# A change to a kernel

A Trainium2 kernel in raw Bass. Each change is traced through the code before it is run; then its result is given, and at the end why.

## The inputs

The reference program's inputs, by name, type and shape:

~~~text
x: float32 [32, 100, 256]
ctx_2048: float32 [32, 1444, 256]
mask_BxS2_ik0: int32 [32, 1444]
g_xattn: float32 [1]
g_ffn: float32 [1]
L0_xattn_Wq: float32 [256, 256]
L0_xattn_bq: float32 [256]
L0_xattn_Wk: float32 [256, 256]
L0_xattn_bk: float32 [256]
L0_xattn_Wv: float32 [256, 256]
L0_xattn_bv: float32 [256]
L0_xattn_Wo: float32 [256, 256]
L0_xattn_bo: float32 [256]
L0_xattn_ln_gamma: float32 [256]
L0_xattn_ln_beta: float32 [256]
L0_xattn_residual_scale: float32 []
L0_ffn_w1: float32 [704, 256]
L0_ffn_w2: float32 [704, 256]
L0_ffn_w3: float32 [256, 704]
~~~

## The kernel

This version passes the check below. Parts that the changes do not touch are left out, as marked.

~~~python
from contextlib import ExitStack
import math
import numpy as np
import concourse.bass as bass
from concourse import mybir
class Batch:
    def __init__(self, n, pair, par, base=0):
        self.n, self.pair, self.par, self.base = n, pair, par, base
        self.row = n - base
    def plus(self, d):
        return Batch(self.n + d, self.pair + (self.par + d) // 2, (self.par + d) % 2, self.base)
class Steps:
    def __init__(self, *names):
        self.names = names
    def after(self, batch, name):
        return batch.n * len(self.names) + (self.names.index(name) + 1)
    def after_row(self, batch, name):
        return batch.row * len(self.names) + (self.names.index(name) + 1)
def whole(n, base=0):
    return Batch(base + n, (base + n) // 2, n % 2, base)
def flamingo_block(nc, x, ctxT, maskT, g_xattn, g_ffn, wqT, bq, wkT, bk, wvT, bv, woT, bo,
# ... lines 22 to 25 left out
    NB, S, H = x.shape
    T = ctxT.shape[2]
    F = w1T.shape[1]
    P = 128
    KT = H // P
    HD = 16
    QR = 32
    NQ = P // QR
    NG = NB * S // P
    RING = 2 * P
    NPR = KT * NQ
    PW = 2 * S
    NT = -(-T // P)
    TT = -(-T // NT)
    TL = [min(TT, T - n * TT) for n in range(NT)]
    NCH = 3
    TPC = NT // NCH
    CW = TPC * TT
    CL = [sum(TL[TPC * u:TPC * (u + 1)]) for u in range(NCH)]
    STEPS = 2
    SPB = 4
# ... lines 47 to 54 left out
    FH = F // 2
# ... lines 56 to 68 left out
    with es:
        def sb(name, shape, dt=f32):
            return es.enter_context(nc.sbuf_tensor(name, shape, dt))
        def bank(name):
            return es.enter_context(nc.psum_tensor(name, [P, 512], f32))
        def sem(name):
            return es.enter_context(nc.semaphore(name))
        identf, identb = sb("identf", [P, P]), sb("identb", [P, P], bf16)
        ones = sb("ones", [P, P])
        submask = sb("submask", [P, 2])
        wq, wo = sb("wq", [P, KT, H]), sb("wo", [P, KT, H])
# ... lines 80 to 97 left out
        x_in = [sb(f"x_in{i}", [S, H]) for i in range(2)]
        x_res = [sb(f"x_res{i}", [P, H]) for i in range(2)]
        xn = sb("xn", [S, H])
# ... lines 101 to 107 stand in the diff
        q_st = [sb(f"q_st{i}", [3 * QR, NQ, KT, PW], f32r) for i in range(2)]
        c_in = [sb(f"c_in{i}", [P, KT, CW]) for i in range(2)]
        c_hi = [sb(f"c_hi{i}", [P, KT, CW], f32r) for i in range(2)]
        c_lo = [sb(f"c_lo{i}", [P, KT, CW], f32r) for i in range(2)]
# ... lines 112 to 118 stand in the diff
        zs = zt
        dl = sb("dl", [P, H])
# ... lines 121 to 143 left out
        mb = bank("mb")
        pvb = bank("pvb")
        mb16 = mb[:, :].bitcast(bf16)
        s_wk, s_wq, s_wv = sem("s_wk"), sem("s_wq"), sem("s_wv")
        s_bias, s_gates, s_rows = sem("s_bias"), sem("s_gates"), sem("s_rows")
        s_w, s_w3, s_mask = sem("s_w"), sem("s_w3"), sem("s_mask")
        s_setp, s_setv = sem("s_setp"), sem("s_setv")
        s_seta, s_sett = sem("s_seta"), sem("s_sett")
        waited, waited_pool, waited_sp = sem("waited"), sem("waited_pool"), sem("waited_sp")
        x_loaded = [sem(f"x_loaded{i}") for i in range(2)]
        c_loaded = [sem(f"c_loaded{i}") for i in range(2)]
        q_stacked = [sem(f"q_stacked{i}") for i in range(2)]
        k_stacked_last = sem("k_stacked_last")
        k_stacked = [sem(f"k_stacked{u}") for u in range(NCH)]
        stored = sem("stored")
        res_loaded = [sem(f"res_loaded{i}") for i in range(2)]
        pool_res, dve_att = sem("pool_res"), sem("dve_att")
        odd_known, care_known = sem("odd_known"), sem("care_known")
        care_c, care_k, care_v = sem("care_c"), sem("care_k"), sem("care_v")
# ... lines 163 to 174 stand in the diff
        KE = Steps(*(f"{u}{o}" for u in range(NCH) for o in range(KT)))
# ... lines 176 to 185 stand in the diff
                    "ha0", "hb0", "ha1", "hb1", "hmax", "hinv", "hs", "hround", "hq", "cy")
        D_P = Steps("r", "rstd2", "ct", "cu")
        D_T = Steps("delta", "x2T", "g0", "u0", "g1", "u1", "hT", "y")
        D_A = Steps("x2T", "t0", "g0", "u0", "t1", "g1", "u1", "hT")
# ... lines 190 to 206 left out
        def e_slot(b, n):
            return (NT * b.par + n) % NE
# ... lines 209 to 214 stand in the diff
                return None
            return whole(g, NG if b.base else 0)
        def res_count(g):
            return 16 * (g.row // 2 + 1 + ((NG + 1 - g.row % 2) // 2 if g.base else 0))
# ... lines 219 to 243 left out
        def _(sp):
            def load_x(b):
                sp.dma_start(x_in[b.par][:, :], x[bass.ds(b.row, 1), :, :].rearrange("o s h -> (o s) h")
                             ).then_inc(x_loaded[b.par], 16)
            def load_c(b, u):
                slot, _n = c_slot(b, u)
                src = ctxT[bass.ds(b.row, 1), :, u * CW:u * CW + CL[u]]
                sp.dma_start(c_in[slot][:, :, 0:CL[u]], src.rearrange("o (k p) t -> p (o k) t", p=P)
                             ).then_inc(c_loaded[slot], 16)
            def stack_k(b, u, quads=range(NQ)):
                slot, _n = c_slot(b, u)
                sp.wait_ge(k_lo_done, KE.after(b, f"{u}{KT - 1}"))
                if not (isinstance(b.n, int) and b.n == 0 and u < NKS):
# ... lines 257 to 259 left out
                    sp.wait_ge(sc_ready, SCORE.after(ob, STEPS * TPC * (ou + 1) - 1))
# ... lines 261 to 265 left out
            def store(g):
                sp.wait_ge(result_done, g.n + 1)
                sp.dma_start(out_rows[P * g.row:P * (g.row + 1), :], y_out[:, :]).then_inc(stored, 16)
            def load_res(g):
                if g.row >= 2:
                    sp.wait_ge(dve_post, D_V.after(g.plus(-2), "x1"))
                elif g.base:
                    sp.wait_ge(dve_post, D_V.after(whole(NG - 1), "x1"))
                sp.dma_start(x_res[g.par][:, :], x_rows[P * g.row:P * (g.row + 1), :]).then_inc(res_loaded[g.par], 16)
            load_x(whole(0))
            sp.dma_start(wk, wkT.rearrange("(k p) n -> p k n", p=P)).then_inc(s_wk, 16)
            load_c(whole(0), 0)
            load_c(whole(0), 1)
            for dst, src in ((gb_row[:, 0:H], gamma), (gb_row[:, H:2 * H], beta), (bo_row, bo), (bv_row, bv)):
                sp.dma_start(dst, src.rearrange("(o n) -> o n", o=1)).then_inc(s_rows, 16)
            sp.dma_start(wo[:, :, :], woT.rearrange("(k p) n -> p k n", p=P)).then_inc(s_rows, 16)
            def load_mask():
                sp.wait_ge(s_setp, SETP["zero"])
                sp.dma_start(m_in[:, 0:NT - 1, :], maskT[0:(NT - 1) * TT, :].rearrange("(n p) b -> p n b", p=TT)
                             ).then_inc(s_mask, 16)
                sp.dma_start(m_in[0:TL[-1], NT - 1, :], maskT[(NT - 1) * TT:T, :]).then_inc(s_mask, 16)
            def load_first_weights():
                for k in range(KT):
                    sp.dma_start(w1s[k], w1T[k * P:(k + 1) * P, :]).then_inc(s_w, 16)
                for k in range(KT):
                    sp.dma_start(w2s[k], w2T[k * P:(k + 1) * P, :]).then_inc(s_w, 16)
            def load_third_weights():
                w3v = w3s.rearrange("p (k n) -> p k n", k=FT)
                sp.dma_start(w3v[:, 0:FT - 1, :], w3T[0:(FT - 1) * P, :].rearrange("(k p) n -> p k n", p=P)).then_inc(s_w3, 16)
                sp.dma_start(w3v[0:FL, FT - 1, :], w3T[(FT - 1) * P:F, :]).then_inc(s_w3, 16)
            def batch(b, own, nxt, nxt2, last_quads=range(NQ)):
                if own:
# ... lines 298 to 306 stand in the diff
                    sp.wait_ge(split_done, SPLIT.after(b.plus(1), "lo0"))
                    load_c(b.plus(1), 2)
                if full_group(b.plus(-2)):
                    store(full_group(b.plus(-2)))
# ... lines 311 to 313 left out
                if nxt2:
                    sp.wait_ge(split_done, SPLIT.after(b.plus(1), "lo1"))
# ... lines 316 to 318 left out
                if nxt2:
                    sp.wait_ge(split_done, SPLIT.after(b.plus(1), "lo2"))
                    load_c(b.plus(2), 1)
            def passes(base):
# ... lines 323 to 326 left out
                load_x(whole(1, base))
                sp.wait_ge(split_done, SPLIT.after(whole(0, base), "lo0"))
# ... lines 329 to 334 stand in the diff
                sp.wait_ge(split_done, SPLIT.after(whole(0, base), "lo2"))
                load_c(whole(1, base), 1)
                for n in range(NB - 2):
# ... lines 338 to 343 left out
                sp.wait_ge(stored, 16 * (last.n + 1))
# ... lines 345 to 347 left out
        def _(pool):
# ... lines 349 to 354 left out
            pool.wait_ge(s_setp, SETP["fill"])
# ... lines 356 to 362 stand in the diff
                pool.sem_inc(waited_pool, 1)
            def mask_of(b):
                pool.wait_ge(s_setv, SETV["hi_all"])
                if b.n >= 2:
# ... lines 367 to 373 stand in the diff
            def residual(g):
                pool.wait_ge(res_loaded[g.par], res_count(g))
                if not g.base and g.row == 0:
# ... lines 377 to 380 left out
            def delta_rstd(b):
                pool.wait_ge(dve_post, D_V.after(b, "var"))
                nc.gpsimd.tensor_tensor(d_r[:, :], d_ve[:, :], minus_half[:, :], ALU.pow).then_inc(pool_post, 1)
            def x1_rstd(b):
                pool.wait_ge(dve_post, D_V.after(b, "var2"))
                nc.gpsimd.tensor_tensor(d_rstd[:, :], d_ve[:, :], minus_half[:, :], ALU.pow).then_inc(pool_post, 1)
            def ffn_factors(b):
                pool.wait_ge(dve_post, D_V.after(b, "ainv"))
                nc.gpsimd.tensor_tensor(tiny[:, 4:5], tiny[:, 3:4], k_tanh[:, :], ALU.mult).then_inc(pool_post, 1)
                pool.wait_ge(pool_post, D_P.after(b, "ct"))
                alone()
# ... lines 392 to 398 stand in the diff
                        nc.gpsimd.dma_start(
                            q_st[b.par][QR * part:QR * (part + 1), j, :, :].bitcast(f32),
                            src[QR * j:QR * (j + 1), :, :, :].rearrange("p k a s -> p k (a s)").bitcast(f32)
# ... lines 402 to 413 left out
            def batch(b, nxt, nxt2=True):
                gd = full_group(b.plus(-1))
                for n in range(NT):
# ... lines 417 to 427 left out
                    if n == 8 and nxt:
# ... lines 429 to 436 stand in the diff
                    nc.gpsimd.memset(big_neg, -INF_TO).then_inc(care_known, 1)
                x_rstd_of(whole(0, base))
# ... lines 439 to 444 stand in the diff
                batch(whole(NB - 1, base), False, False)
                last = full_group(whole(NB - 1, base))
# ... lines 447 to 452 left out
        def _(act):
            act.dma_start(wq[:, :, :], wqT.rearrange("(k p) n -> p k n", p=P)).then_inc(s_wq, 16)
            for i, src in enumerate((g_xattn, g_ffn, res_scale)):
                act.dma_start(scal_row[:, i:i + 1], src.rearrange("(o n) -> o n", o=1)).then_inc(s_gates, 16)
# ... lines 457 to 468 left out
            def value_weights():
                act.wait_ge(s_wv, 16)
                nc.scalar.activation(wv_hi[:, :, :], wv, ACT.Copy).then_inc(s_seta, 1)
            def stack_first(b):
                act.wait_ge(k_lo_done, KE.after(b, f"0{KT - 1}"))
                for j in range(NQ // 2, NQ):
                    for part, src in enumerate((k_hi, k_hi, k_lo)):
                        act.dma_start(k_st[0][QR * part:QR * (part + 1), j, :, 0:CL[0]].bitcast(f32),
                                      src[0][QR * j:QR * (j + 1), :, 0:CL[0]].bitcast(f32)).then_inc(k_stacked[0], 16)
# ... lines 478 to 488 left out
            def exps(b, n, k):
# ... lines 490 to 493 left out
                nc.scalar.activation(e_sb[e_slot(b, n)][0:TL[n], k * SW:(k + 1) * SW].rearrange("p (o c) -> p o c", o=2),
                                     sc[q % NSC][0:TL[n], :, 0:2 * PW],
                                     ACT.Exp, scale=HD ** -0.5).then_inc(exp_done, 1)
            def k_head(b, u, o):
                slot, n = c_slot(b, u)
                act.wait_ge(pe_ctx, CTX.after(b, f"k{u}{o}"))
# ... lines 500 to 503 left out
                nc.scalar.activation(k_hi[slot][:, o, 0:CL[u]], cb[o][:, 0:CL[u]], ACT.Identity,
                                     bias=bk_c[:, o:o + 1]).then_inc(k_hi_done, 1)
            def v_out(b, u, i):
                n = TPC * u + 2 * i
                act.wait_ge(pe_ctx, CTX.after(b, f"v{u}{i}"))
# ... lines 509 to 521 stand in the diff
                u, r = divmod(w, 4)
                if r < 2:
                    k_head(b, u, r)
# ... lines 525 to 541 stand in the diff
                                     ).then_inc(act_post, 1)
            def h_turned(b):
                act.wait_ge(pe_post, D_T.after(b, "hT"))
                nc.scalar.activation(hT[:, :, :], mb16[:, 0:FT * P].rearrange("p (k s) -> p k s", k=FT), ACT.Copy
                                     ).then_inc(act_post, 1)
            def ffn_gate(b, i, mb=mb):
                act.wait_ge(pe_post, D_T.after(b, f"g{i}"))
                act.wait_ge(pool_post, D_P.after(b, "cu"))
                cols = slice(i * FH, (i + 1) * FH)
                nc.scalar.activation(th[:, cols], mb[:, 0:FH], ACT.Tanh, scale=tiny[:, 4:5]).then_inc(act_post, 1)
                nc.scalar.activation(gs[:, cols], mb[:, 0:FH], ACT.Copy).then_inc(act_post, 1)
            def ffn_up(b, i, mb=mb):
                cols = slice(i * FH, (i + 1) * FH)
                act.wait_ge(pe_post, D_T.after(b, f"u{i}"))
                nc.scalar.activation(us[:, cols], mb[:, 0:FH], ACT.Copy, scale=tiny[:, 5:6]).then_inc(act_post, 1)
            def batch(b, own, nxt):
                c, gd, ge = b.plus(1), full_group(b.plus(-1)), full_group(b.plus(-2))
                for n in range(NT):
                    if n < ITEM + 1 and own:
                        ctx_item(b, n - (ITEM + 1) + NT)
                    if n >= ITEM + 1 and nxt:
                        ctx_item(c, n - (ITEM + 1))
# ... lines 564 to 573 stand in the diff
                        ffn_up(gd, n - 9)
                    if gd and n in (8, 9):
                        ffn_gate(gd, n - 8)
                    if not b.base and (b.row, n) in PREPARED:
                        for i in range(2):
                            magnitudes(2 * PREPARED.index((b.row, n)) + i)
                    exps(b, n, 1)
            def passes(base):
                x_turned(whole(0, base))
# ... lines 583 to 589 stand in the diff
                    ctx_item(whole(0, base), w)
                    if w == 1 and not base:
# ... lines 592 to 608 left out
        def _(dve):
            done = []
            def sv(name, ins):
                done.append(name)
                ins.then_inc(s_setv, 1)
# ... lines 614 to 618 left out
            def guard(t, signal, steps, b, step):
# ... lines 620 to 630 left out
                V.scalar_tensor_tensor(t, t, 0.0, pos, ALU.min, ALU.add).then_inc(signal, 1)
# ... lines 632 to 637 left out
                wait("put_lt")
            def v_guard(b, u, i):
# ... lines 640 to 646 stand in the diff
                        guard(t, care_v, GUARD_V, b, f"{n}{a}")
                        V.tensor_tensor(t, t, bias, ALU.subtract).then_inc(care_v, 1)
            def split_head(b, u):
# ... lines 650 to 652 left out
                if not (isinstance(b.n, int) and 3 * b.n + u < 2):
                    pu, pb = (u - 2) % NCH, (b if u == 2 else b.plus(-1))
                    dve.wait_ge(pe_ctx, CTX.after(pb, f"v{pu}1"))
# ... lines 656 to 660 left out
            def split_rest(b, u):
                slot, _n = c_slot(b, u)
                w = CL[u]
                dve.wait_ge(split_done, SPLIT.after(b, f"hi{u}"))
                V.tensor_tensor(c_lo[slot][:, :, 0:w], c_in[slot][:, :, 0:w], c_hi[slot][:, :, 0:w].bitcast(f32),
                                ALU.subtract).then_inc(split_done, 1)
            def watched(b, i, rows_=P):
                return watch[0:rows_, bass.ds(b.row, 1), i:i + 1].rearrange("p b i -> p (b i)")
            def k_rest(b, u, o):
# ... lines 670 to 672 left out
                if b.base:
                    for i, p in enumerate(pieces):
                        cols = slice(p.start, min(p.stop, w))
                        t = g_k[:, 0:cols.stop - cols.start]
                        hi, lo = k_hi[slot][:, o, cols], k_lo[slot][:, o, cols]
                        V.tensor_scalar(t, cb[o][:, cols], bk_c[:, o:o + 1], None, ALU.add).then_inc(care_k, 1)
                        dve.wait_ge(care_k, GUARD_K.after_row(b, f"{u}{o}{i}sum"))
                        guard(t, care_k, GUARD_K, b, f"{u}{o}{i}")
                        V.tensor_copy(hi, t).then_inc(care_k, 1)
                        dve.wait_ge(care_k, GUARD_K.after_row(b, f"{u}{o}{i}hi"))
                        V.tensor_tensor(lo, t, hi.bitcast(f32), ALU.subtract).then_inc(care_k, 1)
                        dve.wait_ge(care_k, GUARD_K.after_row(b, f"{u}{o}{i}lo"))
                    dve.sem_inc(k_lo_done, 1)
                    return
                V.scalar_tensor_tensor(k_lo[slot][:, o, 0:w], cb[o][:, 0:w], bk_c[:, o:o + 1],
                                       k_hi[slot][:, o, 0:w].bitcast(f32), ALU.add, ALU.subtract,
                                       accum_out=watched(b, KT * u + o)).then_inc(k_lo_done, 1)
# ... lines 690 to 700 stand in the diff
                xi = x_in[b.par]
                dve.wait_ge(x_loaded[b.par], 16 * (b.pair + 1))
                xv(V.bn_stats(stat[:, :], xi[:, :]))
            def x_aggr(b):
                x_wait(b, "stats")
                alone()
                xv(V.bn_aggr(mv[:, :], stat[:, :]))
# ... lines 708 to 714 stand in the diff
                    dve.wait_ge(care_x, GUARD_X.after_row(b, "norm"))
                    guard(xn[:, :], care_x, GUARD_X, b, "")
                    dve.sem_inc(dve_x, 1)
# ... lines 718 to 738 stand in the diff
            def d_wait(b, name):
                dve.wait_ge(dve_post, D_V.after(b, name))
            def av(ins):
                ins.then_inc(dve_att, 1)
            def a_wait(b, name):
                dve.wait_ge(dve_att, A_V.after(b, name))
            def attention_read(b):
                dve.wait_ge(pv_done, TILE.after(b, NT - 1))
# ... lines 747 to 766 left out
            def delta_out(b):
                dve.wait_ge(pe_post, D_T.after(b, "delta"))
                if b.base:
                    V.tensor_tensor(dl[:, :], mb[:, 0:H], bo_t[:, :], ALU.add).then_inc(care_d, 1)
                    dve.wait_ge(care_d, GUARD_D.after_row(b, "sum"))
                    guard(dl[:, :], care_d, GUARD_D, b, "")
                    dve.sem_inc(dve_post, 1)
# ... lines 774 to 819 left out
            def hidden_gate(b, i):
                cols = slice(i * FH, (i + 1) * FH)
                dve.wait_ge(act_post, D_A.after(b, f"g{i}"))
                dv(V.scalar_tensor_tensor(th[:, cols], th[:, cols], 1.0, gs[:, cols], ALU.add, ALU.mult))
            def hidden_up(b, i):
                cols = slice(i * FH, (i + 1) * FH)
# ... lines 826 to 843 left out
            def result(b):
                dve.wait_ge(pe_post, D_T.after(b, "y"))
# ... lines 846 to 849 left out
                if b.base:
# ... lines 851 to 853 left out
                    V.tensor_scalar(y_out[:, :], y_out[:, :], tiny[:, 11:12], None, ALU.add).then_inc(result_done, 1)
                else:
                    y.then_inc(result_done, 1)
            def batch(b, nxt, prev, nxt2=True, own=True):
                c, d = b.plus(1), b.plus(-1)
                gd, ge = full_group(d), full_group(b.plus(-2))
                for n in range(NT):
# ... lines 861 to 868 left out
                    if nxt and n == 6:
                        q_head(c)
                    if prev:
                        if n == 2:
# ... lines 873 to 880 stand in the diff
                        clip(b, n - 1)
                    elif prev:
                        clip(d, NT - 1)
                    if nxt and n == 6:
# ... lines 885 to 891 left out
                    if ge and n == 0:
                        for step in (h_scale, h_round, h_quant):
                            step(ge)
                    if not b.base and b.row == 1:
                        if n in (3, 4, 5, 6, 7, 8):
                            for k in range(KT):
# ... lines 898 to 906 stand in the diff
                            sums_inverse(d)
# ... lines 908 to 927 left out
            b0 = whole(0)
# ... lines 929 to 936 left out
            sv("submask", V.tensor_reduce(submask[:, :], identf[:, :].rearrange("p (j a d) -> p a j d", a=2, d=HD),
                                          AX.XY, ALU.add))
# ... lines 939 to 1002 left out
            def passes(base):
# ... lines 1004 to 1042 left out
                if not base:
# ... lines 1044 to 1048 left out
                    V.tensor_reduce(odd[:, :], seen, AX.X, ALU.add).then_inc(odd_known, 1)
# ... lines 1050 to 1065 left out
        def _(pe):
            T_ = nc.tensor
            def setup_rows():
# ... lines 1069 to 1073 left out
                T_.matmul(sc[0][:, 1, H:2 * H], ones[0:1, :], bv_row, start=True, stop=True)
                T_.matmul(sc[0][:, 1, 0:H], ones[0:1, :], bo_row, start=True, stop=False)
                for k in range(KT):
                    last = T_.matmul(sc[0][:, 1, 0:H], bv_rep[:, k, :], wo[:, k, :], start=False, stop=k == KT - 1)
# ... lines 1078 to 1084 stand in the diff
                if k == 0 and n % TPC == 0:
                    pe.wait_ge(k_stacked[n // TPC], stacked_count(b, n // TPC))
                    if not b.base and b.row == NB - 1 and n // TPC == NCH - 1:
# ... lines 1088 to 1093 left out
                for e in range(SPB):
                    pr = SPB * k + e
# ... lines 1096 to 1099 left out
            def pv(b, n, half, first_batch=False):
                if half == 0:
# ... lines 1102 to 1106 left out
                    if n == 0 and not first_batch:
                        pe.wait_ge(dve_att, A_V.after(b.plus(-1), "z1"))
                e = e_sb[e_slot(b, n)]
                for a in range(2):
                    for j in range(NQ):
# ... lines 1112 to 1118 stand in the diff
                if half == 1:
                    last.then_inc(pv_done, 1)
            def k_item(b, u, o, half):
                slot, n = c_slot(b, u)
                w = CL[u]
                if half == 0:
                    if o == 0:
                        pe.wait_ge(split_done, SPLIT.after(b, f"lo{u}"))
# ... lines 1127 to 1135 left out
                if half == 1:
                    last.then_inc(pe_ctx, 1)
            def v_item(b, u, i, half):
# ... lines 1139 to 1148 left out
                if half == 1:
                    last.then_inc(pe_ctx, 1)
            def ctx_item(b, w, half):
                u, r = divmod(w, 4)
                if r < 2:
                    k_item(b, u, r, half)
                else:
                    v_item(b, u, r - 2, half)
            def x_turn(b, user, older):
                pe.wait_ge(dve_x, X_V.after(b, "xn"))
                if user:
# ... lines 1160 to 1177 stand in the diff
                    pe.wait_ge(result_done, g.n)
                cols = slice(P * g.row % RING, P * g.row % RING + P)
                for k in range(KT):
                    last = T_.matmul(mb[:, 0:H], oT[:, k, cols], wo[:, k, :], start=k == 0, stop=k == KT - 1)
                last.then_inc(pe_post, 1)
            def x2_turn(b):
                pe.wait_ge(dve_post, D_V.after(b, "x2q"))
                for k in range(KT):
                    last = T_.transpose(mb16[:, k * P:(k + 1) * P], x2q[:, k * P:(k + 1) * P], identb[:, :])
                last.then_inc(pe_post, 1)
            def up(b, i, second, bank=None):
# ... lines 1189 to 1202 left out
                last.then_inc(pe_post, 1)
            def h_turn(b):
                pe.wait_ge(dve_post, D_V.after(b, "hq"))
                for k in range(FT):
                    last = T_.transpose(mb16[:, k * P:(k + 1) * P], hq[:, k * P:(k + 1) * P], identb[:, :])
                last.then_inc(pe_post, 1)
            def down(b):
# ... lines 1210 to 1214 left out
                last.then_inc(pe_post, 1)
            def batch(b, own, nxt, prev):
                c, d = b.plus(1), b.plus(-1)
                gd, ge = full_group(d), full_group(b.plus(-2))
                first = not prev
                for n in range(NT):
# ... lines 1221 to 1233 left out
                    context(0)
                    if not b.base and b.row == 1 and n == 2:
# ... lines 1236 to 1252 stand in the diff
                        if n in (9, 10):
                            up(gd, n - 9, 1)
                    attend()
                    if not nxt and n == NT - 1:
# ... lines 1257 to 1268 left out
            b0 = whole(0)
            pe.wait_ge(s_setp, SETP["fill"])
            keep_warm(cb[1], 24)
            pe.wait_ge(s_setp, SETP["identb"])
# ... lines 1273 to 1279 stand in the diff
                    setup_rows()
                    pe.wait_ge(s_setv, SETV["wv_lo"])
                ctx_item(b0, w, 0)
                ctx_item(b0, w, 1)
            pe.wait_ge(s_setv, SETV["bv"])
            def passes(base):
# ... lines 1286 to 1292 stand in the diff
                for n in range(NB - 1):
                    batch(whole(n, base), True, True, n > 0)
                e = whole(NB - 1, base)
# ... lines 1296 to 1305 left out
                if not base:
                    pe.wait_ge(odd_known, 2)
                    T_.matmul(pvb[:, 0:1], ones[:, :], odd[:, :], start=True, stop=True).then_inc(s_sett, 1)
# ... lines 1309 to 1345 left out
~~~

## The check

Each version is built for the chip and then run in the instruction-level simulator with its race detector on. The run must end, and the outputs must be finite and agree with the reference within bounds. A version can fail by a data race, a semaphore race, a deadlock, NaN or inf, wrong values, a read of memory that it has not written, or a refusal by the build. The simulator fills memory that was never written with NaN and refuses most reads of bytes that still belong to an earlier tile.

## Change 1, to the kernel above

~~~diff
--- before.py
+++ after.py
@@ -101,7 +101,7 @@
         stat, mv = sb("stat", [S, 6]), sb("mv", [S, 2])
         x_ve, x_rstd = sb("x_ve", [S, 1]), sb("x_rstd", [S, 1])
         minus_half = sb("minus_half", [P, 1])
-        xnT = sb("xnT", [P, KT, S])
+        xnT, q_next = sb("xnT", [P, KT, PW]), sb("q_next", [P, KT, S])
         bqm = sb("bqm", [P, KT, 2])
         bd = sb("bd", [P, KT, 2, S])
         bd_hi, bd_lo = sb("bd_hi", [P, KT, 2, S], f32r), sb("bd_lo", [P, KT, 2, S], f32r)
@@ -112,7 +112,7 @@
         k_hi = [sb(f"k_hi{i}", [P, KT, CW], f32r) for i in range(2)]
         k_lo = [sb(f"k_lo{i}", [P, KT, CW], f32r) for i in range(2)]
         k_st = [sb(f"k_st{i}", [3 * QR, NQ, KT, CW], f32r) for i in range(NKS)]
-        v_sb = sb("v_sb", [TT, NT, NPR, 4, HD])
+        v_sb = sb("v_sb", [TT, NT, NPR, 3, HD])
         hi_b = [sb(f"hi_b{i}", [TT, NT]) for i in range(2)]
         e_sb = [sb(f"e_sb{i}", [P, EW]) for i in range(NE)]
         zt, pT, oT = sb("zt", [P, KT, S]), sb("pT", [P, KT, S]), sb("oT", [P, KT, RING])
@@ -163,12 +163,12 @@
         care_x, care_q, care_d, care_y = sem("care_x"), sem("care_q"), sem("care_d"), sem("care_y")
         sc_ready, exp_done = sem("sc_ready"), sem("exp_done")
         clip_done, pv_done = sem("clip_done"), sem("pv_done")
-        pe_ctx, pe_x, pe_post = sem("pe_ctx"), sem("pe_x"), sem("pe_post")
+        pe_ctx, pe_x, pe_q, pe_post = sem("pe_ctx"), sem("pe_x"), sem("pe_q"), sem("pe_post")
         split_done, k_lo_done = sem("split_done"), sem("k_lo_done")
         k_hi_done, v_done, act_post = sem("k_hi_done"), sem("v_done"), sem("act_post")
-        dve_x, dve_post = sem("dve_x"), sem("dve_post")
-        act_x, result_done = sem("act_x"), sem("result_done")
-        pool_x, pool_post = sem("pool_x"), sem("pool_post")
+        dve_x, dve_q, dve_post = sem("dve_x"), sem("dve_q"), sem("dve_post")
+        act_x, act_q, result_done = sem("act_x"), sem("act_q"), sem("result_done")
+        pool_x, pool_mask, pool_post = sem("pool_x"), sem("pool_mask"), sem("pool_post")
         CLEAN = ("gt", "lt", "pos", "nan", "put_gt", "put_lt")
         SPLIT = Steps(*(f"{p}{u}" for u in range(NCH) for p in ("hi", "lo")))
         CTX = Steps(*(f"{w}{u}{i}" for u in range(NCH) for w in ("k", "v") for i in range(2)))
@@ -176,10 +176,8 @@
         VE = Steps(*(f"{u}{i}" for u in range(NCH) for i in range(2)))
         TILE = Steps(*range(NT))
         SCORE = Steps(*range(NT * STEPS))
-        X_V = Steps("stats", "aggr", "var", "xn", "hi", "lo")
-        X_A = Steps("xnT", *(f"bd{k}{a}" for k in range(KT) for a in range(2)))
-        X_P = Steps("rstd", "mask")
-        X_T = Steps("xT", "q")
+        X_V, Q_V = Steps("stats", "aggr", "var", "xn"), Steps("hi", "lo")
+        Q_A = Steps(*(f"bd{k}{a}" for k in range(KT) for a in range(2)))
         A_V = Steps("p0", "z0", "p1", "z1", "zs", "rz", "oT")
         D_V = Steps("dl", "stats", "aggr", "var", "dg", "x1", "stats2", "aggr2",
                     "var2", "x2n", "amax", "ainv", "as", "round", "x2q",
@@ -209,6 +207,10 @@
         def stacked_count(b, u):
             own = b.base or isinstance(b.n, int) and b.n == NB - 1
             return 16 * 3 * NQ * (b.n + 1) - (16 * 3 * (NQ - NQ // 2) if own and u == NCH - 1 else 0)
+        def asked(b):
+            return (b.row + 1) // 2 + 1 + (NB // 2 + 1 if b.base else 0)
+        def half_of(b):
+            return slice(0, S) if b.row % 2 else slice(S, 2 * S)
         def full_group(b):
             g = S * (b.row + 1) // P - 1
             if b.row < 0 or g < S * b.row // P:
@@ -298,9 +300,9 @@
                     stack_k(b, 1)
                 if not b.base and b.row == 0:
                     load_first_weights()
-                if nxt2:
-                    sp.wait_ge(dve_x, X_V.after(b, "xn"))
-                    load_x(b.plus(2))
+                if nxt2 and b.row + 3 < NB:
+                    sp.wait_ge(dve_x, X_V.after(b.plus(1), "xn"))
+                    load_x(b.plus(3))
                 if full_group(b):
                     load_res(full_group(b))
                 if nxt:
@@ -329,6 +331,8 @@
                 load_c(whole(0, base), 2)
                 if not base:
                     load_mask()
+                sp.wait_ge(dve_x, X_V.after(whole(0, base), "xn"))
+                load_x(whole(2, base))
                 stack_k(whole(0, base), 0, range(NQ) if base else range(NQ // 2))
                 sp.wait_ge(split_done, SPLIT.after(whole(0, base), "lo1"))
                 load_c(whole(1, base), 0)
@@ -356,7 +360,7 @@
             for m in (identf, identb):
                 nc.gpsimd.affine_select(out=m[:, :], in_=m[:, :], compare_op=ALU.not_equal, fill=1.0, base=0,
                                         pattern=[[-1, P]], channel_multiplier=1).then_inc(s_setp, 1)
-            nc.gpsimd.memset(v_sb[:, :, :, 1:3, :], 1.0 + 1e-8)
+            nc.gpsimd.memset(v_sb[:, :, :, 1:2, :], 1.0 + 1e-8)
             nc.gpsimd.memset(hq[:, F:FT * P], 0.0)
             nc.gpsimd.memset(watch[:, :, :], 0.0).then_inc(s_setp, 1)
             def alone():
@@ -367,7 +371,7 @@
                     pool.wait_ge(clip_done, TILE.after(b.plus(-2), NT - 1))
                 nc.gpsimd.tensor_copy(hi_b[b.par][:, :],
                                       hi_all[:, :, bass.ds(b.row, 1)].rearrange("p n o -> p (n o)")
-                                      ).then_inc(pool_x, 1)
+                                      ).then_inc(pool_mask, 1)
             def x_rstd_of(b):
                 pool.wait_ge(dve_x, X_V.after(b, "var"))
                 nc.gpsimd.tensor_tensor(x_rstd[:, :], x_ve[:, :], minus_half[0:S, :], ALU.pow).then_inc(pool_x, 1)
@@ -392,7 +396,7 @@
                 nc.gpsimd.tensor_scalar(tiny[:, 5:6], tiny[:, 4:5], tiny[:, 3:4], wmean[:, 1:2], ALU.mult, ALU.mult
                                         ).then_inc(pool_post, 1)
             def stack_q(b):
-                pool.wait_ge(dve_x, X_V.after(b, "lo"))
+                pool.wait_ge(dve_q, Q_V.after(b, "lo"))
                 alone()
                 for j in range(NQ):
                     for part, src in enumerate((bd_hi, bd_lo, bd_hi)):
@@ -429,8 +433,8 @@
                         stack_q(b.plus(1))
                     if n == 11 and full_group(b):
                         residual(full_group(b))
-                    if n == 11 and nxt2:
-                        x_rstd_of(b.plus(2))
+                    if n == 11 and nxt2 and b.row + 3 < NB:
+                        x_rstd_of(b.plus(3))
             def passes(base):
                 if base:
                     nc.gpsimd.memset(big_pos, INF_TO)
@@ -439,6 +443,7 @@
                 stack_q(whole(0, base))
                 mask_of(whole(0, base))
                 x_rstd_of(whole(1, base))
+                x_rstd_of(whole(2, base))
                 for n in range(NB - 2):
                     batch(whole(n, base), True)
                 batch(whole(NB - 2, base), True, False)
@@ -509,13 +514,13 @@
                 if not (isinstance(b.n, int) and b.n < 1):
                     act.wait_ge(pv_done, TILE.after(b.plus(-1), n + 1))
                 if TL[n] == TL[n + 1]:
-                    nc.scalar.activation(v_sb[0:TL[n], n:n + 2, :, 0:4:3, :].rearrange("p n q a d -> p (n q) a d"),
+                    nc.scalar.activation(v_sb[0:TL[n], n:n + 2, :, 0:3:2, :].rearrange("p n q a d -> p (n q) a d"),
                                          cb[i][0:TL[n], :].rearrange("p (q a d) -> p q a d", a=2, d=HD), ACT.Copy
                                          ).then_inc(v_done, 1)
                 else:
-                    nc.scalar.activation(v_sb[0:TL[n], n, :, 0:4:3, :],
+                    nc.scalar.activation(v_sb[0:TL[n], n, :, 0:3:2, :],
                                          cb[i][0:TL[n], 0:H].rearrange("p (q a d) -> p q a d", a=2, d=HD), ACT.Copy)
-                    nc.scalar.activation(v_sb[0:TL[n + 1], n + 1, :, 0:4:3, :],
+                    nc.scalar.activation(v_sb[0:TL[n + 1], n + 1, :, 0:3:2, :],
                                          cb[i][0:TL[n + 1], H:2 * H].rearrange("p (q a d) -> p q a d", a=2, d=HD),
                                          ACT.Copy).then_inc(v_done, 1)
             def ctx_item(b, w):
@@ -525,17 +530,21 @@
                 else:
                     v_out(b, u, r - 2)
             def x_turned(b):
-                act.wait_ge(pe_x, X_T.after(b, "xT"))
-                nc.scalar.activation(xnT[:, :, :], mb[:, 0:KT * S].rearrange("p (k s) -> p k s", k=KT), ACT.Copy
+                act.wait_ge(pe_x, b.n + 1)
+                nc.scalar.activation(xnT[:, :, half_of(b)], mb[:, 0:KT * S].rearrange("p (k s) -> p k s", k=KT), ACT.Copy
                                      ).then_inc(act_x, 1)
-            def x_query(b):
-                act.wait_ge(pe_x, X_T.after(b, "q"))
-                if not (isinstance(b.n, int) and b.n < 1):
-                    act.wait_ge(dve_x, X_V.after(b.plus(-1), "lo"))
+            def x_query(b, more):
+                q = mb[:, 0:KT * PW].rearrange("p (k s) -> p k s", k=KT)
+                act.wait_ge(pe_q, asked(b))
+                if more:
+                    nc.scalar.activation(q_next[:, :, :], q[:, :, half_of(b.plus(1))], ACT.Copy)
+                if b.n:
+                    act.wait_ge(dve_q, Q_V.after(b.plus(-1), "lo"))
+                src = q_next[:, :, :] if b.row and b.row % 2 == 0 else q[:, :, half_of(b)]
                 for k in range(KT):
                     for a in range(2):
-                        nc.scalar.activation(bd[:, k, a, :], mb[:, k * S:(k + 1) * S], ACT.Identity,
-                                             bias=bqm[:, k, a:a + 1], scale=submask[:, a:a + 1]).then_inc(act_x, 1)
+                        nc.scalar.activation(bd[:, k, a, :], src[:, k, :], ACT.Identity,
+                                             bias=bqm[:, k, a:a + 1], scale=submask[:, a:a + 1]).then_inc(act_q, 1)
             def x2_turned(b):
                 act.wait_ge(pe_post, D_T.after(b, "x2T"))
                 nc.scalar.activation(x2T[:, :, :], mb16[:, 0:KT * P].rearrange("p (k s) -> p k s", k=KT), ACT.Copy
@@ -564,10 +573,12 @@
                     exps(b, n, 0)
                     if ge and n == 1:
                         h_turned(ge)
-                    if nxt and n == 4:
+                    if b.row == 0 and n == 1:
                         x_turned(c)
+                    if b.row + 2 < NB and n == 4:
+                        x_turned(b.plus(2))
                     if nxt and n == 5:
-                        x_query(c)
+                        x_query(c, c.row % 2 == 1 and c.row + 1 < NB)
                     if gd and n == 7:
                         x2_turned(gd)
                     if gd and n in (9, 10):
@@ -583,7 +594,7 @@
                 if not base:
                     value_bias()
                     act.wait_ge(s_setv, SETV["bqm11"])
-                x_query(whole(0, base))
+                x_query(whole(0, base), False)
                 if not base:
                     value_weights()
                 for w in range(NT - (ITEM + 1)):
@@ -640,7 +651,7 @@
                 dve.wait_ge(v_done, VE.after(b, f"{u}{i}"))
                 for n in (TPC * u + 2 * i, TPC * u + 2 * i + 1):
                     for a in range(2):
-                        t = v_sb[0:TL[n], n, :, 3 * a, :]
+                        t = v_sb[0:TL[n], n, :, 2 * a, :]
                         bias = bv_t[0:TL[n], :].rearrange("p (q a d) -> p q a d", a=2, d=HD)[:, :, a, :]
                         V.tensor_tensor(t, t, bias, ALU.add).then_inc(care_v, 1)
                         dve.wait_ge(care_v, GUARD_V.after_row(b, f"{n}{a}sum"))
@@ -690,11 +701,13 @@
             def clip(b, n):
                 dve.wait_ge(exp_done, SCORE.after(b, STEPS * (n + 1) - 1))
                 if n == 0:
-                    dve.wait_ge(pool_x, X_P.after(b, "mask"))
+                    dve.wait_ge(pool_mask, b.n + 1)
                 e = e_sb[e_slot(b, n)][0:TL[n], :]
                 V.tensor_scalar(e, e, E_LO, hi_b[b.par][0:TL[n], n:n + 1], ALU.max, ALU.min).then_inc(clip_done, 1)
             def xv(ins):
                 ins.then_inc(dve_x, 1)
+            def qv(ins):
+                ins.then_inc(dve_q, 1)
             def x_wait(b, name):
                 dve.wait_ge(dve_x, X_V.after(b, name))
             def x_stats(b):
@@ -708,7 +721,9 @@
                 x_wait(b, "aggr")
                 xv(V.tensor_scalar(x_ve[:, :], mv[:, 1:2], EPS, None, ALU.add))
             def x_norm(b):
-                dve.wait_ge(pool_x, X_P.after(b, "rstd"))
+                dve.wait_ge(pool_x, b.n + 1)
+                if b.n:
+                    dve.wait_ge(pe_x, b.n)
                 norm = V.tensor_scalar(xn[:, :], x_in[b.par][:, :], mv[:, 0:1], x_rstd[:, :], ALU.subtract, ALU.mult)
                 if b.base:
                     norm.then_inc(care_x, 1)
@@ -718,21 +733,21 @@
                 else:
                     xv(norm)
             def q_head(b):
-                dve.wait_ge(act_x, X_A.after(b, "bd11"))
+                dve.wait_ge(act_q, Q_A.after(b, "bd11"))
                 if not (isinstance(b.n, int) and b.n < 1):
                     pb = b.plus(-1)
                     dve.wait_ge(q_stacked[pb.par], 16 * 3 * NQ * (pb.pair + 1))
                 if b.base:
                     for k in range(KT):
                         guard(bd[:, k, :, :].rearrange("p a s -> p (a s)"), care_q, GUARD_Q, b, f"{k}")
-                xv(V.tensor_copy(bd_hi[:, :, :, :], bd[:, :, :, :]))
+                qv(V.tensor_copy(bd_hi[:, :, :, :], bd[:, :, :, :]))
             def q_rest(b):
-                x_wait(b, "hi")
+                dve.wait_ge(dve_q, Q_V.after(b, "hi"))
                 lo, q, hi = (t[:, :, :, :].rearrange("p k a s -> p (k a s)") for t in (bd_lo, bd, bd_hi))
                 if b.base:
-                    xv(V.tensor_tensor(lo, q, hi.bitcast(f32), ALU.subtract))
+                    qv(V.tensor_tensor(lo, q, hi.bitcast(f32), ALU.subtract))
                 else:
-                    xv(V.scalar_tensor_tensor(lo, q, 0.0, hi.bitcast(f32), ALU.add, ALU.subtract,
+                    qv(V.scalar_tensor_tensor(lo, q, 0.0, hi.bitcast(f32), ALU.add, ALU.subtract,
                                               accum_out=watched(b, KT * NCH)))
             def dv(ins):
                 ins.then_inc(dve_post, 1)
@@ -873,8 +888,8 @@
                             attention_out(d)
                         if gd and n in (9, 10):
                             hidden_gate(gd, n - 9)
-                    if nxt2 and n == 11:
-                        x_norm(b.plus(2))
+                    if nxt2 and b.row + 3 < NB and n == 11:
+                        x_norm(b.plus(3))
                     if ge and n == 2:
                         result(ge)
                     if n:
@@ -898,9 +913,14 @@
                                 (w12_scaled, w12_low, w12_high)[(n - 3) % 3]((n - 3) // 3, k)
                         if n in (9, 10, 11):
                             (w3_scaled, w3_low, w3_high)[n - 9]()
-                    if nxt2 and n == 9:
+                    if b.row == 0 and n == 1:
                         x_stats(b.plus(2))
                         x_aggr(b.plus(2))
+                    if b.row == 0 and n == 3:
+                        x_norm(b.plus(2))
+                    if nxt2 and b.row + 3 < NB and n == 9:
+                        x_stats(b.plus(3))
+                        x_aggr(b.plus(3))
                     if prev:
                         if n == 1:
                             attention_read(d)
@@ -1078,7 +1098,7 @@
                 last.then_inc(s_sett, 1)
             def weight_sums():
                 pe.wait_ge(s_seta, SETA["abs5"])
-                pe.wait_ge(act_x, X_A.after(whole(1), "bd11"))
+                pe.wait_ge(act_q, Q_A.after(whole(1), "bd11"))
                 T_.matmul(mb[:, 0:6], ones[:, :], wabs[:, :], start=True, stop=True).then_inc(s_sett, 1)
             def scores(b, n, k):
                 q = n * STEPS + k
@@ -1112,7 +1132,7 @@
                         pr = half * NQ + j
                         col = half * PW + a * S
                         last = T_.matmul(pvb[QR * j:QR * (j + 1), col:col + S],
-                                         v_sb[0:TL[n], n, pr, 2 * a:2 * a + 2, :].rearrange("p x d -> p (x d)"),
+                                         v_sb[0:TL[n], n, pr, a:a + 2, :].rearrange("p x d -> p (x d)"),
                                          e[0:TL[n], pr * PW + a * S:pr * PW + (a + 1) * S],
                                          start=(n == 0 and half == 0 and a == 0), stop=(n == NT - 1),
                                          skip_group_check=True)
@@ -1160,18 +1180,19 @@
                     pe.wait_ge(dve_post, D_V.after(user, "dl"))
                 elif older:
                     pe.wait_ge(result_done, older.n + 1)
-                elif not b.base and b.row == 2:
+                elif not b.base and b.row == 3:
                     pe.wait_ge(s_setv, SETV["mean"])
                 for k in range(KT):
                     last = T_.transpose(mb[:, k * S:(k + 1) * S], xn[:, k * P:(k + 1) * P], identf[0:S, 0:S])
                 last.then_inc(pe_x, 1)
-            def x_query(b):
-                pe.wait_ge(act_x, X_A.after(b, "xnT"))
+            def x_query(b, more):
+                pe.wait_ge(act_x, b.n + (2 if more else 1))
+                cols = slice(0, PW) if more else half_of(b)
                 for o in range(KT):
                     for k in range(KT):
-                        last = T_.matmul(mb[:, o * S:(o + 1) * S], wq[:, k, o * P:(o + 1) * P], xnT[:, k, :],
-                                         start=k == 0, stop=k == KT - 1)
-                last.then_inc(pe_x, 1)
+                        last = T_.matmul(mb[:, o * PW + cols.start:o * PW + cols.stop], wq[:, k, o * P:(o + 1) * P],
+                                         xnT[:, k, cols], start=k == 0, stop=k == KT - 1)
+                last.then_inc(pe_q, 1)
             def delta(g, d):
                 pe.wait_ge(dve_att, A_V.after(d, "oT"))
                 if g.n:
@@ -1236,17 +1257,21 @@
                         weight_sums()
                     if ge and n == 2:
                         down(ge)
-                    if nxt:
-                        if n == 4:
-                            x_turn(c, gd, ge)
-                        if n == 5:
-                            x_query(c)
+                    if b.row == 0 and n == 1:
+                        pe.wait_ge(act_q, Q_A.after(b, "bd11"))
+                        x_turn(c, None, None)
+                    if n == 4 and b.row + 2 < NB:
+                        if b.row == 0:
+                            pe.wait_ge(act_x, c.n + 1)
+                        x_turn(b.plus(2), gd, ge)
+                    if n == 5 and nxt and c.row % 2 == 1:
+                        x_query(c, c.row + 1 < NB)
                     if gd:
                         if n == 3:
                             delta(gd, d)
                         if n == 7:
                             if nxt:
-                                pe.wait_ge(act_x, X_A.after(c, "bd11"))
+                                pe.wait_ge(act_q, Q_A.after(c, "bd11"))
                             x2_turn(gd)
                         if n == 8:
                             up(gd, 0, 0)
@@ -1273,7 +1298,7 @@
             x_turn(b0, None, None)
             keep_warm(cb[1], 5)
             pe.wait_ge(s_wq, 16)
-            x_query(b0)
+            x_query(b0, False)
             pe.wait_ge(s_setv, SETV["wk_lo"])
             for w in range(NT - ITEM):
                 if w == 2:
@@ -1286,7 +1311,7 @@
                 if base:
                     b = whole(0, base)
                     x_turn(b, None, None)
-                    x_query(b)
+                    x_query(b, False)
                     for w in range(NT - ITEM):
                         ctx_item(b, w, 0)
                         ctx_item(b, w, 1)
~~~

### Trace

1. Hunks in order.
 - xnT widens to [P,KT,PW]; q_next is new.
 - v_sb goes from 4 to 3 blocks of HD.
 - Semaphores pe_q, dve_q, act_q and pool_mask are split off; X_V loses hi/lo; Q_V and Q_A are new.
 - asked and half_of are new.
 - SP loads x three batches ahead.
 - Pool: the memset shrinks, the mask counts on pool_mask, x_rstd runs three ahead.
 - ACT: v_out strides, x_turned, x_query with q_next, new places in the loop.
 - DVE: v_guard index, waits in clip and x_norm, q_head/q_rest on dve_q, new places for stats and norm.
 - PE: pv slice, x_turn and x_query on bank mb, weight_sums on act_q.

2. v_sb. Before, the blocks were v0, one, one, v1, read with `2 * a:2 * a + 2`. Now they are v0, one, v1, read with `a:a + 2`: a=0 gives v0,one and a=1 gives one,v1, the same order. `0:3:2` names blocks 0 and 2, v_guard's `2 * a` names 0 and 2, and the memset `1:2` fills block 1. The (n q) merge still has one stride, 48 elements. Space falls by far more than xnT and q_next add.

3. Sizes. The row tests (`b.row == 1` before the first group's work, row parity) fit S=64, taken here: PW=128, KT=2, so the query uses mb columns 0:256 of 512. full_group then exists for odd rows only, and NB is even. Each matmul writes 128 columns at most within one bank. Each `start` comes after the other o's group has finished, so clearing the bank's bits loses nothing.

4. Query count. asked gives row 0:1, rows 1 and 2:2, rows 3 and 4:3, row NB-1: NB/2+1. PE issues row 0 alone, then pairs at even rows, then the odd last row alone: NB/2+1 per pass, which matches the added base term.

5. x normalisation order. xn is one buffer. Could x_norm overwrite it before the transpose? `dve.wait_ge(pe_x, b.n)` closes that. DVE order is stats(2), aggr(2) at row 0 n=1, norm(2) at n=3, stats(3) at n=9, norm(3) at n=11, so the four X_V counts stay sequential. Pool's x_rstd for batch 2 waits "var" of batch 2, count 11, which follows xn(1) at 8, so x_rstd is not overwritten early. norm(2) needs pe_x 2, from row 0's x_turn(c) at n=1; that needs xn(1) from the prologue. No cycle appears.

6. x_in. Batch b waits xn(b+1), then loads b+3 into the same slot; batch 2 waits xn(0). x_loaded still counts one load per pair index. pool_mask and pool_x each get one increment per batch, so `b.n + 1` is the right value for both, second pass included.

7. xnT halves. At even row e with e+2 < NB, n=4 writes half S:2S with row e+2; n=5 queries rows e+1 and e+2 after act_x reaches c.n+2. At row e+1, n=4, half 0:S is rewritten; ACT's x_query(c) at row e had already waited on pe_q, so the read is over. Row 0 uses S:2S; ACT waited for its query before x_turned(2).

8. q_next. ACT copies it before the four bd writes of the odd row. It is read one batch later, after `act.wait_ge(dve_q, Q_V.after(b.plus(-1), "lo"))`, which follows act_q bd11 of the odd row and hence the copy. The next copy into it waits on pe_q for a query that PE issues behind scores that need q_stacked, which follows q_head and hence the bd11 of those reads.

9. Bank mb, first rows. Row 0 n=1 waits act_q bd11 of row 0; n=4 waits act_x c.n+1. Row 1 n=2 weight_sums waits bd11 of batch 1, when q_next is already copied; x_turn(3) then waits "mean". In the second pass row 1 has no such wait: can x_turn(3) overwrite the query ACT reads? Scores of row 1 come earlier on PE and need q_stacked, which follows q_head, which follows bd11. Ordered.

10. Bank mb, middle. Odd row o: x_turn(o+2) waits result_done of ge. The next mb writer is delta at row o+1 n=3, behind dve_att "oT", pv_done, clip and the exps ACT issued after x_turned(o+2). Even row: x_turn waits "dl", the query waits act_x, and x2_turn at n=7 waits bd11. All hold.

11. Bank mb, last even row, b=NB-2. gd exists, so delta writes mb at n=3 and DVE's delta_out reads it. `n == 4 and b.row + 2 < NB` is false, so the x_turn that carried the "dl" wait is gone. x_query(NB-1, False) at n=5 waits only act_x NB, met one row earlier. Is delta_out's read ordered before that write? No direct wait is left on this path.

12. Indirect orders. PE runs scores and `context(0)` between. Items alternate over cb[o]; a v item reusing a bank that a k item filled needs DVE's k_rest for it, and pv needs clip, which DVE issues at `clip(b, n - 1)`. DVE completes in order, so such a wait on a DVE step later than delta_out orders the read. x2_turn at n=7 needs a long DVE chain after "dl", which suggests delta_out sits near n=3, ahead of clip(b,3) at n=4. The lag of attend, the value of ITEM, the waits in v_item and the place of delta_out are in lines left out, so this order is plausible but not proved.

13. ACT deadlock check. At row 0 n=1 ACT waits pe_x 2, which needs xn(1) and bd11 of row 0, both earlier; n=4 waits for x_turn(2), whose xn(2) comes at DVE n=3. Neither waits on later ACT work on the printed lines.

14. Weighing. The counts, halves, loads and v_sb layout agree through both passes. The riskiest access is the lone query at row NB-2, where the direct "dl" wait was lost; only the in-order DVE steps that PE waits for, directly or through other engines, can cover it. No printed line shows the race to be reachable, so a pass is the forecast, by a modest margin, with a data race on mb as the alternative.

Verdict before the run: it passes the check (chance of passing: 57 in 100).

### Result

The version failed with a data race.

~~~text
PsumBankConflict: PSUM bank conflict (core 0): PE WRITE(mb) and the earlier DVE READ(mb) both use PSUM bank 6, partitions 0-31, and nothing orders them: the earlier instruction is DVE instruction #1758 and engine PE is only synchronized with DVE instructions through #1756.
Prior Instruction I-16841 : DVE TensorScalarPtr wait:S[pe_post]>=177 out=[dt.float32@dl_set:[[256, 128], [1, 256]], dt.float32@watch_set+183:[[256, 128], [1, 1]]] in=[dt.float32@mb_set:[[512, 128], [1, 256]], 0, dt.float32@bo_t_set:[[256, 128], [1, 256]]] op0=AluOpType.add reverse0=False op1=AluOpType.add reverse1=False apply_transpose=False is_tensor_scalar_addr=False is_scalar_tensor_tensor=True is_tensor_tensor_scan=False negate_second_output=False  update:S[dve_post]++1
Current Instruction I-61019 :  PE Matmult wait:S[act_x]>=32 out=[dt.float32@mb_set:[[512, 128], [1, 100]]] in=[dt.float32@xnT_set:[[400, 128], [1, 100]], dt.float32@wq_set:[[512, 128], [1, 128]]] start_tensor_calc=True stop_tensor_calc=False tile_size=(128, 128) tile_position=(0, 0) 
~~~

## Trying a fix

Step 11 found this fault. The prior instruction's `pe_post` 177 = 22 * 8 + 1 marks group 22's `delta_out` read; the current instruction's `act_x` 32 marks `x_query(c, False)` in batch 30. PE knows DVE only through #1756, not #1758. That lone query needs `x_turn`'s lost waits.

~~~diff
--- before.py
+++ after.py
@@ -1266,4 +1266,9 @@
                         x_turn(b.plus(2), gd, ge)
                     if n == 5 and nxt and c.row % 2 == 1:
+                        if c.row + 1 == NB:
+                            if gd:
+                                pe.wait_ge(dve_post, D_V.after(gd, "dl"))
+                            elif ge:
+                                pe.wait_ge(result_done, ge.n + 1)
                         x_query(c, c.row + 1 < NB)
                     if gd:
~~~

The "dl" wait puts the DVE read of `mb` before the query's first write, in both passes; the `elif` does the same for `result` when no group is pending. Earlier even rows keep these waits in `x_turn`. No count or space changes. A deadlock is unlikely, since other rows wait for "dl" at n=4 already. The main risk is a fault in the second pass that the first one hid, around the prologue lines left out. Chance of passing: 83 in 100.

The patched version passed the check.

The run confirms that the restored wait orders the lone query after the read of `mb`, in the first pass; the patched version was not run on a chip. It cures the fault and keeps the change. With `gd` present at row 30 in both passes, `elif ge` never ran and is not proven. At that row PE gives up issuing the query while `delta_out` still reads.

## Why change 1 failed

The deciding rule is the check's: a PE write and a DVE read of one PSUM bank and quadrant need an order that some wait supplies. Before the change `x_turn(c, gd, ge)` ran at n == 4 for every `nxt`, and its "dl" wait also covered the `x_query` behind it on PE.

A chip could be harmed too, if the accesses overlap in time: the Trainium skill's PSUM page says that a TensorE write overlapping a VectorE read of one bank and quadrant raises PSUM_COLLISION, and that the reader mostly gets wrong data. Without an overlap in time the order still matters: the lone query writes columns 0:100 and 200:300 of `mb`, and `delta_out` reads columns 0:256, so a query that writes first leaves it wrong values.

The trace in hindsight. Step 11 found the place: "No direct wait is left on this path". Step 12 then excused it with "such a wait on a DVE step later than delta_out orders the read", without exhibiting any wait that does so, and step 14 turned that into a pass. The printed code gave good reason to forecast a failure, though lines left out could have held another order.

Step 3 is also wrong. The `xnT` row of 400 elements in the message is KT * PW with KT = 2, so PW is 200 and S is 100, not 64. A paired query matmul writes 200 columns and not 128 at most, the query spans 400 columns, and full groups are not confined to odd rows: rows 1, 2 and 3 complete groups 0, 1 and 2, and row 4 completes none. Step 10's split into odd rows with `ge` and even rows with `gd` falls with it. The bank still holds 400 columns, and the patched version has the same layout.

To carry over. When a producer is moved ahead and skipped in the last trips, list the waits it also carried for its neighbour on the same engine, and in each trip where the neighbour runs without the producer, name the wait, or the chain of waits, that still gives it the order it needs.
